# A change to a kernel

A Trainium2 kernel in raw Bass. Each change is traced through the code before it is run; then its result is given, and at the end why.

## The inputs

From the reference program:

~~~python
kernel_name = 'mk_seq_postln_d1_jaxref_r8_bbe017'
_drawn_inputs = setup_inputs
def setup_inputs(seed: int=0):
    np.random.seed(seed)
    _w = jnp.asarray
    def _L0_attn_setup():
        import jax, jax.numpy as jnp
        import numpy as np
        B, L, D_IN, D_OUT, H = (4, 256, 128, 128, 16)
        DH = D_OUT // H
        EPS = 1e-06
        def _rmsnorm(x, w):
            var = jnp.mean(jnp.square(x), axis=-1, keepdims=True)
            return x * jax.lax.rsqrt(var + EPS) * w
        key = jax.random.key(seed)
        ks = jax.random.split(key, 12)
        s_in = 1.0 / np.sqrt(D_IN)
        s_out = 1.0 / np.sqrt(D_OUT)
        return {'x': jax.random.normal(ks[0], (B, L, D_IN), jnp.float32), 'Wq': jax.random.normal(ks[1], (D_OUT, D_IN), jnp.float32) * s_in, 'Wk': jax.random.normal(ks[2], (D_OUT, D_IN), jnp.float32) * s_in, 'Wv': jax.random.normal(ks[3], (D_OUT, D_IN), jnp.float32) * s_in, 'Wg': jax.random.normal(ks[4], (D_OUT, D_IN), jnp.float32) * s_in, 'Wb': jax.random.normal(ks[5], (D_OUT, D_IN), jnp.float32) * s_in, 'Wa': jax.random.normal(ks[6], (H, D_IN), jnp.float32) * s_in, 'dt_bias': jnp.ones((H,), jnp.float32), 'A_log': jnp.log(jax.random.uniform(ks[7], (H,), jnp.float32, 0.001, 16.0)), 'norm_w': jnp.ones((DH,), jnp.float32), 'Wo': jax.random.normal(ks[8], (D_OUT, D_OUT), jnp.float32) * s_out, 'bo': jnp.zeros((D_OUT,), jnp.float32)}
    _L0_attn_in = _L0_attn_setup()
    def _L0_ffn_setup():
        import jax, jax.numpy as jnp
        import numpy as np
        S, B, H, I, E = (64, 2, 128, 352, 8)
        key = jax.random.key(seed)
        ks = jax.random.split(key, 5)
        return {'hidden_states': jax.random.normal(ks[0], (S, B, H), dtype=jnp.float32), 'router_w': jax.random.normal(ks[1], (E, H), dtype=jnp.float32) * 0.02, 'gate_w': jax.random.normal(ks[2], (E, I, H), dtype=jnp.float32) * 0.02, 'up_w': jax.random.normal(ks[3], (E, I, H), dtype=jnp.float32) * 0.02, 'down_w': jax.random.normal(ks[4], (E, H, I), dtype=jnp.float32) * 0.02}
    _L0_ffn_in = _L0_ffn_setup()
    _d = {'L0_attn_x': _L0_attn_in['x'], 'L0_attn_Wq': _L0_attn_in['Wq'], 'L0_attn_Wk': _L0_attn_in['Wk'], 'L0_attn_Wv': _L0_attn_in['Wv'], 'L0_attn_Wg': _L0_attn_in['Wg'], 'L0_attn_Wb': _L0_attn_in['Wb'], 'L0_attn_Wa': _L0_attn_in['Wa'], 'L0_attn_dt_bias': _L0_attn_in['dt_bias'], 'L0_attn_A_log': _L0_attn_in['A_log'], 'L0_attn_norm_w': _L0_attn_in['norm_w'], 'L0_attn_Wo': _L0_attn_in['Wo'], 'L0_attn_bo': _L0_attn_in['bo'], 'L0_ffn_router_w': _L0_ffn_in['router_w'], 'L0_ffn_gate_w': _L0_ffn_in['gate_w'], 'L0_ffn_up_w': _L0_ffn_in['up_w'], 'L0_ffn_down_w': _L0_ffn_in['down_w']}
    _x0 = _d['L0_attn_x']
    _d['L0_attn_x'] = jax.random.normal(jax.random.fold_in(jax.random.key(seed), 1), (16, 512, 128), dtype=_x0.dtype)
    del _x0
    return _d
def setup_inputs(seed=0):
    import zlib
    import numpy as np
    out = dict(_drawn_inputs(seed))
    spreads = {'L0_attn_dt_bias': (1.0, 0.6), 'L0_attn_norm_w': (1.0, 0.2), 'L0_attn_bo': (0.0, 0.1)}
    factors = {'L0_ffn_router_w': 6.232,
     'L0_ffn_gate_w': 5.903,
     'L0_ffn_up_w': 5.862,
     'L0_ffn_down_w': 5.863}
    for name, (base, spread) in spreads.items():
        noise = np.random.default_rng([zlib.crc32(name.encode()), seed]).standard_normal(out[name].shape)
        drawn = base * np.exp(spread * noise) if base else spread * noise
        out[name] = jnp.asarray(drawn.astype(out[name].dtype))
    for name, factor in factors.items():
        out[name] = (out[name] * factor).astype(out[name].dtype)
    return out
~~~

## The kernel

This version passes the check below. Parts that the changes do not touch are left out, as marked.

~~~python
from contextlib import ExitStack
import concourse.bass as bass
from concourse import mybir
F32 = mybir.dt.float32
I32 = mybir.dt.int32
ALU = mybir.AluOpType
ACT = mybir.ActivationFunctionType
AX = mybir.AxisListType.X
P = 128
NB, L, D = 16, 512, 128
H, DH = 16, 8
T, C = 32, 4
NW, NCH = L // T, T // C
WN = NB * T
NN = NB * NCH
TW = WN // P
NT = NW * TW
E, I = 8, 352
# ... lines 19 to 30 left out
def block_kernel(nc, t):
    ctx = ExitStack()
    with ctx:
# ... lines 34 to 57 left out
        logits = sb("logits", [P, NT, E])
        token = logits[:, :, :].rearrange("p t e -> p (t e)")[:, 0:NT]
# ... lines 60 to 85 left out
        v_s = sa("v_s", [P, WN])
# ... lines 87 to 93 left out
        z_h = sa("z_h", [P, 2 * T])
        z_relu, z_log = sa("z_relu", [P, 2 * T]), sa("z_log", [P, 2 * T])
# ... lines 96 to 107 left out
        q_norm = [sa(f"q_norm{n}", [P, 2 * T]) for n in range(3)]
# ... lines 109 to 113 left out
        y_sq = sa("y_sq", [P, DH, 2 * T])
        y_rms = sa("y_rms", [P, 2 * T])
        y_n = sa("y_n", [P, DH, 2 * T])
# ... lines 117 to 120 left out
        psum = ctx.enter_context(nc.psum_tensor("banks", [P, 8, WN], F32))
        pb = [psum[:, n, :] for n in range(8)]
        chain_ps, y_ps, post_ps = pb[0:2], pb[2:4], pb[4]
        pre_ps = psum[:, 5:8, :]
        d_last = pre_ps[:, 0, :].rearrange("p (n j c) -> p n j c", j=C, c=NCH)
        s_const, s_setup, s_neg_a = sem("s_const"), sem("s_setup"), sem("s_neg_a")
        s_wk, s_early, s_zero, s_head = sem("s_wk"), sem("s_early"), sem("s_zero"), sem("s_head")
        s_xct = [sem(f"s_xct{n}") for n in range(2)]
        s_xres, s_fold = sem("s_xres"), sem("s_fold")
        s_kst, s_qst, s_vst, s_bst, s_zst, s_yst = (sem(f"s_{n}st") for n in "kqvbzy")
        s_kld, s_qld, s_vld, s_bld, s_zld, s_yld = (sem(f"s_{n}ld") for n in "kqvbzy")
        act, dve, pool, pe = (Steps(sem(f"s_{n}")) for n in ("act", "dve", "pool", "pe"))
        att.close()
        gate_up_we = sb("gate_up_we", [P, E, 2, I])
        down_we = sb("down_we", [P, IC, E, D])
        NR, NX, NV, NG, NH, NO = 32, 4, 24, 6, 3, 12
        PE_TAIL, ACT_TAIL, DVE_TAIL = 6, 4, 6
        w_tile = [sb(f"w_tile{n}", [P, I + IC * P]) for n in range(NG)]
        xs_t = [sb(f"xs_t{n}", [P, P]) for n in range(NX)]
        silu = two("silu", [P, IC * P])
        hid = [sb(f"hid{n}", [P, IC * P]) for n in range(NH)]
        res2_sq = two("res2_sq", [P, D + 1])
        var2, rstd2 = sb("var2", [P, NF]), sb("rstd2", [P, NF])
        xs = [sb(f"xs{n}", [P, D + 1]) for n in range(TA)]
        res2 = [sb(f"res2_{n}", [P, D + 1]) for n in range(TA)]
        xs += [sb(f"xs{n}", [P, D + 1]) for n in range(TA, NR)]
        res2 += [sb(f"res2_{n}", [P, D + 1]) for n in range(TA, NV)]
        rows_out = [sb(f"rows_out{n}", [P, D]) for n in range(NO)]
        side = pre_ps[:, 2, :]
        tail_cand, tail_before = (side[:, n:n + TW * E].rearrange("p (t e) -> p t e", e=E) for n in (2 * P, 2 * P + TW * E))
        tail_top, tail_place = side[:, 3 * P:3 * P + TW], side[:, 3 * P + TW:3 * P + 2 * TW]
        down_mean = side[:, 3 * P + 2 * TW:3 * P + 2 * TW + IC * E]
        cand, before = (chain_ps[1 - n][:, 2 * P:2 * P + TW * E].rearrange("p (t e) -> p t e", e=E) for n in range(2))
        top, place_f = (chain_ps[1 - n][:, 3 * P:3 * P + TW] for n in range(2))
        s_iota, s_wexp = sem("s_iota"), sem("s_wexp")
        s_table_a, s_table_b, s_fill, s_pad = sem("s_table_a"), sem("s_table_b"), sem("s_fill"), sem("s_pad")
        s_sorted_a, s_sorted = sem("s_sorted_a"), sem("s_sorted")
        s_xs, s_scat = [sem(f"s_xs{n}") for n in range(NR)], [sem(f"s_scat{n}") for n in range(NO)]
        s_w = [sem(f"s_w{n}") for n in range(NG)]
        s_wpad, s_wmean, s_wdown = sem("s_wpad"), sem("s_wmean"), sem("s_wdown")
        s_xturn, s_xt, s_gate, s_up, s_silu, s_hid, s_down, s_sum, s_var, s_rstd, s_norm = (
            sem(f"s_{n}") for n in ("xturn", "xt", "gate", "up", "silu", "hid", "down", "sum", "var2", "rstd2", "norm"))
        down_ps = pb[1:3]
        def turn_ps(tile):
            return pb[0] if tile < TA or tile % 2 == 0 else pb[7]
        def g_ps(tile):
            return pb[5] if tile < TA or tile % 2 == 0 else pb[3]
        def u_ps(tile):
            return pb[6] if tile < TA or tile % 2 == 0 else pb[4]
        def same_bank(tile):
# ... lines 171 to 176 stand in the diff
        def end_of(r):
            return end_at[2] if r == WA else end_at[r % 2]
        n_table_a, n_steps_a, n_table_b = 14, 16, 18
        def table_a(eng, k):
            v = nc.vector
            at = 64
            counts, shifted, whole, ends = (side[0:1, at + n * E:at + (n + 1) * E] for n in range(4))
            past = side[0:1, at + 4 * E:at + 4 * E + TA * E].rearrange("p (s e) -> p s e", e=E)
            row, expert_ps = (side[0:1, at + 4 * E + TA * (E + n):at + 4 * E + TA * (E + n + 1)] for n in range(2))
            over_s = lambda x: x.unsqueeze(1).to_broadcast([1, TA, E])
            steps = iota_t[:, 0:TA].unsqueeze(2).to_broadcast([1, TA, E])
            if k:
                eng.wait_ge(s_table_a, k)
            else:
                eng.wait_ge(s_iota, 16)
            if k == 0:
                ins = v.tensor_copy(counts, end_of(WA)[0:1, :])
            if k == 1:
                ins = v.tensor_tensor(tiles_i[:, :], counts, region_at[0:1, :], ALU.subtract)
            if k == 2:
                ins = v.tensor_scalar(shifted.bitcast(I32), tiles_i[:, :], P.bit_length() - 1, None, ALU.logical_shift_right)
            if k == 3:
                ins = v.tensor_copy(whole, shifted.bitcast(I32))
            if k == 4:
                ins = v.tensor_tensor_scan(ends, ones[0:1, 0:E], whole, 0.0, ALU.mult, ALU.add)
            if k == 5:
                ins = v.tensor_tensor(past, over_s(ends), steps, ALU.is_le)
            if k == 6:
                ins = v.tensor_reduce(expert_f[:, 0:TA], past, AX, ALU.add)
            if k == 7:
                ins = v.tensor_reduce(expert_ps, past, AX, ALU.add)
            if k == 8:
                ins = v.tensor_scalar(coef[:, :], whole, -float(P), float(REGION), ALU.mult, ALU.add)
            if k == 9:
                ins = v.tensor_tensor(past, past, over_s(coef[:, :]), ALU.mult)
            if k == 10:
                ins = v.tensor_reduce(row, past, AX, ALU.add)
            if k == 11:
                ins = v.scalar_tensor_tensor(row, iota_t[:, 0:TA], float(P), row, ALU.mult, ALU.add)
            if k == 12:
                ins = v.scalar_tensor_tensor(row_expert[0][:, 0:TA], row, float(E), expert_f[:, 0:TA], ALU.mult, ALU.add)
            if k == 13:
                ins = v.tensor_copy(expert_at[0][:, 0:TA], expert_ps)
            if k == 14:
                ins = v.tensor_scalar(capped[:, 1:E + 1], ends, float(TA), None, ALU.min)
            if k == 15:
                ins = v.tensor_tensor(done_a[:, 0:E], capped[:, 1:E + 1], capped[:, 0:E], ALU.subtract)
            ins.then_inc(s_table_a, 1)
# ... lines 225 to 470 left out
        z_dram = z_dram[0:P * 2 * T]
# ... lines 472 to 477 left out
        class Body:
            def __init__(self, steps, eng, win, dry):
                self.steps, self.eng, self.dry = steps, eng, dry
                self.win, self.ahead, self.near, self.prv, self.old = win, win + 2, win + 1, win - 1, win - 2
                self.load, self.pre = 0 <= win + 2 < NW, 0 <= win + 1 < NW
                self.route = 0 <= win - 3 < NW - 3
# ... lines 484 to 490 left out
            def wait(self, steps, label, win):
                if not self.dry and (label, win) in steps.at:
                    self.eng.wait_ge(steps.sem, steps.at[label, win])
# ... lines 494 to 499 left out
        def pe_body(b):
# ... lines 501 to 520 left out
            def start_up():
                k_at, q_at, z_at, v_at, b_at, g_at = pb[5], pb[6], pb[7], post_ps, y_ps[0], y_ps[1]
# ... lines 523 to 540 left out
                project("k", 1, k_at, 1)
                b.wait(act, "tanh", 0)
                project("b", 4, b_at, 1)
                b.wait(act, "silu", 0)
                project("g", 3, g_at, 1)
                b.wait(act, "z_s", 0)
                project_heads("z", z_at, 1)
                b.wait(act, "kq_s", 0)
                project("q", 0, q_at, 1)
                b.wait(dve, "v_s", 0)
                project("v", 2, v_at, 1)
                b.wait(act, "k_ln", 0)
                b.wait(act, "k_sq", 1)
                k_norms(chain_ps[1], 1)
                if not b.dry:
                    b.eng.wait_ge(s_const, n_const)
                b.wait(dve, "kk3", 0)
                lag_sums("kk", 0, chain_ps[0][:, 256:512], 0, 96)
            def y_chunks(win, m):
                out = y_ps[win % 2].rearrange("p (n c) -> p c n", c=NCH)[:, 4 * m:4 * m + 4, :]
                def go():
                    for d in range(DH):
                        i = mm(out, ident[:, :], q_prod[m][:, :, d, :], start=(m == 0 and d == 0),
                               stop=(d == DH - 1), skip_group_check=True)
                    return i
                b.step(f"y{m}", win, go)
            def y_deltas():
                y = y_ps[p % 2].rearrange("p (n m) -> p n m", m=C * NCH)
                def go():
                    at = 0
                    for d in range(C):
                        size = (C - d) * NCH
                        i = mm(y[:, :, d * NCH:], ident[:, :], y_prod[:, at:at + DH * 2 * size], start=False, stop=True,
                               skip_group_check=True)
                        at += DH * 2 * size
                    return i
                b.step("y", p, go)
            def post_of(win):
                return pre_ps[:, 1, :] if win == NW - 2 else post_ps
            def residual(win):
                bank = post_of(win)
                def go():
                    mm(bank, ident[:, :], bias_o[:, :].unsqueeze(1).to_broadcast([P, TW, D]),
                       start=True, stop=False, skip_group_check=True)
                    for i in range(TW):
                        last = mm(bank[:, i * D:(i + 1) * D], x_res[:, i * P:(i + 1) * P], center[:, :],
                                  start=False, stop=False, skip_group_check=True)
                    return last
                b.wait_dma(s_xres, win + 1)
# ... lines 590 to 595 stand in the diff
                    b.wait(act, "k_ln", NW - 1)
                    b.wait(dve, "before", NW - 4)
                    b.wait(dve, "ends", NW - 4)
                if win == NW - 1:
                    b.wait(act, "logits", NW - 3)
                    b.wait(act, "y_r0", win)
                b.step("res", win, go)
            def attention(win):
                bank = post_of(win)
                def go():
                    for i in range(TW):
                        last = mm(bank[:, i * D:(i + 1) * D], ctx_t[:, i * P:(i + 1) * P], w_o[:, :],
                                  start=False, stop=True, skip_group_check=True)
                    return last
                b.wait(pool, "ctx", win)
                b.step("attn", win, go)
            def turn(win):
                def go():
                    for i in range(TW):
                        last = tr(post_of(win)[:, i * P:(i + 1) * P], x1_all[:, win * TW + i, 0:D], ident[:, :])
                    return last
                b.wait(act, "x1_3", win)
                b.step("turn", win, go)
            def router(win):
                def go():
                    for i in range(TW):
                        last = mm(post_of(win)[:, i * E:(i + 1) * E], x1_ct[:, i, :], w_r[:, :], start=True, stop=True)
                    return last
                b.wait(act, "x1_ct", win)
                b.step("router", win, go)
            def count(r):
                out = count_of(r)
                def go():
                    hot = one_hot[:, :, :].rearrange("p t e -> p (t e)")
                    last = mm(out, below[:, :], hot, start=True, stop=False, skip_group_check=True)
                    for s in range(1, TW + 1):
                        last = mm(out[:, s * E:(TW + 1) * E], ones[:, :], hot[:, 0:(TW + 1 - s) * E],
                                  start=False, stop=(s == TW), skip_group_check=True)
                    return last
                b.wait(dve, "one_hot", r)
                b.step("count", r, go)
            def y_sums(win, out):
                def go():
                    for d in range(DH):
                        mm(out, ident[:, :], y_sq[:, d, :], start=(d == 0), stop=False)
                    return mm(out, ident[:, :], q_norm[win % 3][:, :], start=False, stop=True)
                b.wait(act, "y_sq", win)
                b.step("ms", win, go)
            def late_chunks(label, first, last):
                out = y_ps[w % 2 if b.last else p % 2].rearrange("p (n c) -> p c n", c=NCH)[:, first:last, :]
                def go():
                    for d in range(DH):
                        i = mm(out, ident[:, :], q_prod[1][:, first - 4:last - 4, d, :], start=False,
                               stop=(d == DH - 1), skip_group_check=True)
                    return i
                b.wait(pool, f"q_prod{last - 1}", NW - 1)
                b.step(label, NW - 1, go)
            if b.start:
                start_up()
                return
            if b.last:
                residual(o)
                attention(o)
                b.wait(pool, "q_prod7", p)
                y_chunks(p, 1)
# ... lines 661 to 667 stand in the diff
                router(o)
                residual(p)
                b.wait(pool, "q_prod3", w)
                b.wait(act, "y_sq", w - 2)
                b.wait(dve, "y_n7", w - 2)
                y_chunks(w, 0)
                attention(p)
                late_chunks("y1", 4, 6)
                late_chunks("y1_6", 6, 7)
                turn(p)
                router(p)
                return
            if b.tail:
# ... lines 681 to 687 stand in the diff
                    expert_pe(b.eng, -3)
                    expert_pe(b.eng, -2)
                residual(p)
                if not b.dry:
                    expert_pe(b.eng, -1)
                    expert_pe(b.eng, 0)
                attention(p)
                if not b.dry:
                    expert_pe(b.eng, 1)
                count(NW - 3)
                if not b.dry:
                    expert_pe(b.eng, 2)
                turn(p)
                if not b.dry:
                    expert_pe(b.eng, 3)
                b.wait(dve, "before", NW - 3)
                b.wait(dve, "ends", NW - 3)
                count(NW - 2)
                router(p)
                if not b.dry:
                    expert_pe(b.eng, 4)
                    expert_pe(b.eng, 5)
                b.wait(dve, "before", NW - 2)
                b.wait(dve, "ends", NW - 2)
                count(NW - 1)
                return
            if b.load:
                b.wait_dma(s_xct[a % 2], a // 2 + 1)
                b.wait(act, "k_ln", a - 1)
                b.wait(act, "kq_s", a - 1)
                b.wait(dve, "k_n", a - 1)
                project("b", 4, pre_ps[:, 0, :])
                project("g", 3, pre_ps[:, 1, :])
                if w:
                    b.wait(dve, "qkd3", a - 2)
                else:
                    b.wait(dve, "v_s", 1)
                project_heads("z", zv_ps(a))
            if b.load and b.chain and w:
                b.wait(act, "y_sq", w - 2)
                b.wait(dve, "y_n7", w - 2)
                def keep_warm():
                    for _ in range(3):
                        i = mm(y_ps[w % 2], ident[:, :], x_ct[a % 2][:, :], start=True, stop=True, skip_group_check=True)
                    return i
                b.step("warm", w, keep_warm)
            if b.post:
                b.wait(pool, "q_prod7", p)
                y_chunks(p, 1)
            if b.load:
                if w == 0:
                    b.wait(dve, "z_s", 1)
                    b.wait(act, "q_sq", 0)
                    b.wait(pool, "qk3", 0)
                    lag_sums("kkqk", 0, pre_ps[:, 2, :], 96, 256)
                b.wait(act, "z_s", a)
                project("v", 2, zv_ps(a))
                b.wait(act, "tanh", a)
                project("k", 1, pre_ps[:, 0, :])
                project("q", 0, pre_ps[:, 1, :])
            if b.post:
# ... lines 749 to 761 stand in the diff
                lag_sums("kkqk", n, pre_ps[:, 2, :], 0, 320)
# ... lines 763 to 768 stand in the diff
            if b.chain:
                b.wait(pool, "q_prod3", w)
                b.wait(act, "y_sq", w - 2)
                b.wait(dve, "y_n7", w - 2)
                y_chunks(w, 0)
            if b.out:
                turn(o)
                router(o)
        def act_body(b):
            w, a, n, p, o = b.win, b.ahead, b.near, b.prv, b.old
            A = nc.scalar.activation
            def keep_delta(g):
                win, c = g // NCH, g % NCH
                to = d_keep[win % 2][:, :, :, c] if win < NW - 1 else d_last[:, :, :, c]
                b.wait(pool, "y_prod3", win - 2)
                b.step(f"d_keep{c}", win, lambda: A(to, chain_ps[(g + 1) % 2][:, P:P + 64].rearrange("p (n j) -> p n j", j=C),
                                                    ACT.Copy))
            def take(g):
                if g < 0 or g >= NN:
                    return
                win, c = g // NCH, g % NCH
                bank = chain_ps[g % 2]
                s_in = bank[:, 0:P].rearrange("p (e b d) -> p e b d", e=DH, b=2)
                to = upd[:, :, C].rearrange("p (e b d) -> p e b d", e=DH, b=2)
                b.wait(pool, "gam3", win)
                b.wait_chunks(s_prod, g + 1)
                if g < NN - 1 and not b.dry:
                    for m in range(2):
                        A(to[:, :, m, :], s_in[:, :, m, :], ACT.Copy, scale=decays[win % 2][:, m, 3, c:c + 1]).then_inc(s_dec, 1)
                if g:
                    keep_delta(g - 1)
                b.wait(pool, f"q_prod{(g - 4) % NCH}", (g - 4) // NCH)
                b.step(f"s_keep{c}", win, lambda: A(s_keep[g % 4][:, :, :].rearrange("p d n -> p n d"),
                                                    bank[:, 0:P].rearrange("p (n d) -> p n d", d=DH), ACT.Copy))
            def fill(pair):
                win, m = pair // 4, pair % 4
                if win < 0 or win >= NW:
                    return
                b.wait_chunks(s_read, 2 * (pair - 1))
                b.wait_dma(s_vld, win + 1)
                at = 2 * (pair % 2)
                b.step(f"fill{m}", win, lambda: A(prod[:, at:at + 2, :, DH],
                                                  v_h[win % 3][:, :, 2 * m:2 * m + 2].rearrange("p n c -> p c n"), ACT.Copy))
            def y_square():
                b.wait(pe, "y", p)
# ... lines 814 to 820 stand in the diff
                b.wait(act, "y_r0", p)
                b.step("y_r1", p, lambda: A(y_rms[:, :], y_rms[:, :], ACT.Exp, scale=-0.5))
            def softplus(win):
                b.wait_dma(s_zld, win + 1)
                b.wait(act, "alpha", win - 1)
                b.step("z_relu", win, lambda: A(z_relu[:, :], z_h[:, :], ACT.Relu, bias=dt_h[:, 0:1]))
                b.wait(pool, "z_sum", win - 1)
                b.step("z_abs", win, lambda: A(z_log[:, :], z_h[:, :], ACT.Abs, bias=dt_h[:, 0:1]))
                b.wait(act, "z_abs", win)
                b.step("z_exp", win, lambda: A(z_log[:, :], z_log[:, :], ACT.Exp, scale=-1.0))
                b.wait(act, "z_exp", win)
                b.step("z_ln", win, lambda: A(z_log[:, :], z_log[:, :], ACT.Ln, bias=1.0))
            def decay_of(win):
                al = a_h[win % 2][:, :, :, :]
                b.wait(pool, "z_sum", win)
                b.wait(dve, "qkd3", win - 2)
                b.wait(pool, "gam3", win - 2)
                b.step("alpha", win, lambda: A(al.rearrange("p b j c -> p (b j c)"), z_relu[:, :], ACT.Exp, scale=neg_a[:, 0:1]))
                b.wait_chunks(s_upd, NCH * (win - 1))
                b.wait(act, "alpha", win)
                b.step("decay_ends", win, lambda: A(decays[win % 2][:, :, 0:8:7, :], al[:, :, 0:4:3, :], ACT.Copy))
            def q_squares(win):
                b.wait_dma(s_qld, win + 1)
                b.wait(pe, "kkqk", win - 1 if win > 1 else None)
                b.step("q_sq", win, lambda: A(kkqk[:, :, 256:320] if win else y_sq[:, :, :],
                                              q_h[win % 2][:, :, :, :, :].rearrange("p d b j c -> p d (b j c)"), ACT.Square))
            def solve_ends(win):
                b.wait_dma(s_bld, win + 1)
                b.wait_chunks(s_mix, NCH * (win - 1))
                diag = solve[win % 2][:, :, :, :, :].rearrange("p c n i j -> p n (i j) c")[:, :, 0:16:5, :]
                b.step("solve0", win, lambda: A(diag, b_h[win % 2][:, :, :, :], ACT.Copy, scale=-1.0))
            def post_of(win):
                return pre_ps[:, 1, :] if win == NW - 2 else post_ps
            def variance(win):
                b.wait(pe, "attn", win)
                b.wait(act, "ln_ln", win - 1)
                for i in range(TW):
                    b.step(f"var{i}", win, lambda: A(post_sq[:, i, :], post_of(win)[:, i * D:(i + 1) * D], ACT.Square,
                                                     accum_out=var[:, i:i + 1]))
                b.wait(act, f"var{TW - 1}", win)
                b.wait(act, "x1_3", win - 1)
            def log_root(win):
                b.step("ln_ln", win, lambda: A(rstd[:, :], var[:, :], ACT.Ln, bias=ln_eps[:, 0:1], scale=1.0 / D))
                b.wait(act, "ln_ln", win)
                b.step("ln_r", win, lambda: A(rstd[:, :], rstd[:, :], ACT.Exp, scale=-0.5))
            def x1(win):
                at = win * TW
                if win < NW - 1:
                    b.wait(act, "ln_r", win)
# ... lines 870 to 878 left out
            def router_logits(win):
                at = win * TW
                b.wait(pe, "router", win)
                b.step("logits", win, lambda: A(logits[:, at:at + TW, :],
                                                post_of(win)[:, 0:TW * E].rearrange("p (i e) -> p i e", i=TW), ACT.Copy))
            def start_up():
# ... lines 885 to 927 left out
                b.step("kq_s", 1, lambda: A(kq_s[:, :, :], pre_ps[:, 0:2, :], ACT.Copy))
# ... lines 929 to 985 left out
            if b.load:
# ... lines 987 to 990 left out
                b.step("silu", a, lambda: A(gate[a % 5][:, :], pre_ps[:, 1, :], ACT.Silu))
                b.wait_dma(s_bst, a)
                b.step("tanh", a, lambda: A(beta[:, :], pre_ps[:, 0, :], ACT.Tanh, scale=0.5))
# ... lines 994 to 1004 left out
            if b.pre:
                decay_of(n)
                q_squares(n)
            if b.load:
                b.wait(pe, "v", a)
                b.wait_dma(s_vst, a)
                b.step("v_s", a, lambda: A(v_s[:, :], zv_ps(a), ACT.Copy, scale=-1.0))
# ... lines 1012 to 1014 left out
            if b.load:
                b.wait(dve if a > 2 else pool, "k_n", a - 1)
                b.wait(pe, "q", a)
                b.step("k_sq", a, lambda: A(k_sq[:, :], pre_ps[:, 0, :], ACT.Square))
                b.wait_dma(s_qst, a)
                b.step("kq_s", a, lambda: A(kq_s[:, 1, :], pre_ps[:, 1, :], ACT.Copy))
# ... lines 1021 to 1026 left out
            if b.load:
                b.wait(pe, "nk", a)
                b.step("k_ln", a, lambda: A(k_sq[:, :], pre_ps[:, 1, :], ACT.Ln))
# ... lines 1030 to 1034 left out
            if b.pre:
# ... lines 1036 to 1049 left out
        def pool_body(b):
# ... lines 1051 to 1177 left out
            if b.pre:
# ... lines 1179 to 1191 left out
            if b.pre:
# ... lines 1193 to 1202 left out
            if b.pre:
# ... lines 1204 to 1217 left out
            if b.pre:
# ... lines 1219 to 1231 left out
            if b.pre:
# ... lines 1233 to 1247 left out
            if b.pre:
# ... lines 1249 to 1259 left out
        def dve_body(b):
            w, a, n, p, o = b.win, b.ahead, b.near, b.prv, b.old
            v = nc.vector
            ps, al, dk, qd = pre_ps[:, 2, :], a_h[n % 2], decays[n % 2], qkd[n % 2]
# ... lines 1264 to 1267 left out
            def y_n_part(i, parts=1):
                b.step(f"y_n{i + parts - 1}", p, lambda: v.tensor_tensor(
                    y_n[:, i:i + parts, :], y_ps[p % 2][:, i * 2 * T:(i + parts) * 2 * T].rearrange("p (e n) -> p e n", e=parts),
                    y_rms[:, :].unsqueeze(1).to_broadcast([P, parts, 2 * T]), ALU.mult))
# ... lines 1272 to 1277 left out
            def route_part(r, k):
                cand_r, before_r, top_r, place_r = (cand, before, top, place_f) if r < NW - 3 else (
                    tail_cand, tail_before, tail_top, tail_place)
                over_t = lambda x: x.unsqueeze(2).to_broadcast([P, TW, E])
                over_e = lambda x: x.unsqueeze(1).to_broadcast([P, TW, E])
                part_logits = logits[:, r * TW:(r + 1) * TW, :]
                hot = one_hot[:, 0:TW, :]
                if k == 0:
                    b.wait(act, "logits", r)
                    b.step("top", r, lambda: v.tensor_reduce(top_r, part_logits, AX, ALU.max))
                if k == 1:
                    b.wait(dve, "top", r)
                    b.step("best", r, lambda: v.tensor_tensor(cand_r, part_logits, over_t(top_r), ALU.is_equal))
                if k == 2:
                    b.wait(dve, "best", r)
                    b.step("cand", r, lambda: v.scalar_tensor_tensor(cand_r, cand_r, -float(E),
                                                                     over_e(iota_e[:, :]), ALU.mult, ALU.add))
                if k == 3:
                    b.wait(dve, "cand", r)
                    b.step("first", r, lambda: v.tensor_reduce(low[:, :], cand_r, AX, ALU.min))
                if k == 4:
                    b.wait(dve, "first", r)
                    b.step("one_hot", r, lambda: v.tensor_tensor(hot, cand_r, over_t(low[:, :]), ALU.is_equal))
                if k == 5:
                    b.wait(pe, "count", r)
                    b.wait(dve, "ends", r - 1)
                    b.step("before", r, lambda: v.tensor_tensor(
                        before_r, count_of(r)[:, 0:TW * E].rearrange("p (t e) -> p t e", e=E),
                        over_e(end_of(r)[:, :]), ALU.add))
                if k == 6:
                    b.step("ends", r, lambda: v.tensor_tensor(end_of(r + 1)[:, :], count_of(r)[:, TW * E:(TW + 1) * E],
                                                              end_of(r)[:, :], ALU.add))
                if k == 7:
                    b.wait(dve, "before", r)
                    b.step("mine", r, lambda: v.tensor_tensor(before_r, before_r, hot, ALU.mult))
                if k == 8:
                    b.wait(dve, "mine", r)
                    b.step("place_f", r, lambda: v.tensor_reduce(place_r, before_r, AX, ALU.add))
                if k == 9:
                    b.wait(dve, "place_f", r)
                    b.step("place", r, lambda: v.tensor_copy(place[:, r * TW:(r + 1) * TW], place_r))
            def start_up():
# ... lines 1320 to 1325 left out
                b.step("v_s", 0, lambda: v.tensor_scalar(v_s[:, :], post_ps, -1.0, None, ALU.mult))
# ... lines 1327 to 1333 left out
                b.step("v_s", 1, lambda: v.tensor_scalar(v_s[:, :], post_ps, -1.0, None, ALU.mult))
# ... lines 1335 to 1344 left out
                b.wait(pe, "kk", 0)
                b.wait(act, "silu", 1)
                kkd_ps, u1_ps = y_ps[1][:, 0:96], y_ps[1][:, 96:480].rearrange("p (n j c) -> p n j c", j=3, c=NCH)
                u2_ps = y_ps[0][:, 0:256].rearrange("p (n j c) -> p n j c", j=2, c=NCH)
                u3_ps = y_ps[0][:, 256:384].rearrange("p (n j c) -> p n j c", j=1, c=NCH)
                for d in range(1, C):
                    mul(f"kkd{d}", lag(kkd_ps, lag_at[d], d), lag(chain_ps[0][:, 256:352], lag_at[d], d),
                        (a_h[0][:, :, 1:4, :], decays[0][:, :, 4:7:2, :], decays[0][:, :, 5:6, :])[d - 1])
                b.wait_dma(s_bld, 1)
                for label, d, u in (("u1", 1, u1_ps), ("u1_s", 1, u1), ("u2", 2, u2_ps), ("u3", 3, u3_ps)):
                    size = (C - d) * NCH
                    b.wait(dve, f"kkd{d}", 0)
                    mul(label, u[:, :, :, :].rearrange("p (e b) j c -> p e b (j c)", b=2),
                        bh[:, :, d:C, :].rearrange("p (e b) j c -> p e b (j c)", b=2),
                        kkd_ps[:, lag_at[d]:lag_at[d] + 2 * size].rearrange("p (b n) -> p b n", b=2).unsqueeze(1)
                        .to_broadcast([P, DH, 2, size]))
                b.wait(dve, "u2", 0)
                mul("u_far", u_tmp[:, :, 0, :], u2_ps[:, :, 1, :], u1[:, :, 0, :])
                mul("solve1", sv[:, :, 4:16:5, :], u1_ps[:, :, :, :], bh[:, :, 0:3, :])
                b.wait(dve, "u_far", 0)
                b.wait(dve, "u3", 0)
                mul("u3_a", u3_ps[:, :, 0, :], u3_ps[:, :, 0, :], u_tmp[:, :, 0, :], ALU.subtract)
                b.wait(dve, "u3_a", 0)
                mul("u_near", u_tmp[:, :, :, :], u1_ps[:, :, 1:3, :], u1[:, :, 0:2, :])
                b.wait(dve, "u_near", 0)
                mul("u2_a", u2_ps[:, :, :, :], u2_ps[:, :, :, :], u_tmp[:, :, :, :], ALU.subtract)
                b.wait(dve, "u2_a", 0)
                mul("u_last", u_tmp[:, :, 0, :], u2_ps[:, :, 0, :], u1[:, :, 2, :])
                mul("solve2", sv[:, :, 8:16:5, :], u2_ps[:, :, :, :], bh[:, :, 0:2, :])
                b.wait(dve, "u_last", 0)
                mul("u3_b", u3_ps[:, :, 0, :], u3_ps[:, :, 0, :], u_tmp[:, :, 0, :], ALU.subtract)
                b.wait(dve, "u3_b", 0)
                mul("solve3", sv[:, :, 12, :], u3_ps[:, :, 0, :], bh[:, :, 0, :])
            def first_queries(k):
                b.wait(pe, "kkqk", 0)
                if k == 0:
                    b.step("q_norm", 0, lambda: v.tensor_scalar(q_norm[0][:, :], ps[:, 256:320], DH * DH * RMS_EPS, None,
                                                                ALU.mult))
                    b.step("qkd0", 0, lambda: v.tensor_copy(qkd[0][:, 0:64], ps[:, 96:160]))
                else:
                    at, dk0 = lag_at[k], decays[0]
                    by0 = (a_h[0][:, :, 1:4, :], dk0[:, :, 4:7:2, :], dk0[:, :, 5:6, :])
                    b.step(f"qkd{k}", 0, lambda: v.tensor_tensor(lag(qkd[0], at + 64, k), lag(ps, at + 160, k), by0[k - 1],
                                                                 ALU.mult))
            def early(c):
                if b.post and c == 3:
                    b.wait_dma(s_yst, p)
                if b.pre and c == 4:
                    b.wait(pool, "gam3", n)
# ... lines 1394 to 1400 stand in the diff
                    last_between(c, k)
                    return
                if w == 0 and c == 2 and 0 <= k < 4:
# ... lines 1404 to 1415 stand in the diff
                if b.post and (c, k) in y_n_at:
                    y_n_part(y_n_at[c, k])
                if b.pre and c == 4 and 0 <= k < 3:
                    if k == 0:
                        b.wait(pe, "kkqk", n)
                    kkd_part(k + 1)
                if b.load and c == 5 and k == 0:
# ... lines 1423 to 1429 stand in the diff
                    b.step("qkd0", n, lambda: v.tensor_copy(qd[:, 0:64], ps[:, 96:160]))
                if b.pre and c == 6 and 1 <= k < 4:
                    qkd_part(k)
            def last_between(c, k):
                r = w - 3
                if c == 2 and 0 <= k:
                    route_part(r, k)
                if c == 3 and 0 <= k < 3:
                    route_part(r, 5 + k)
                if c == 3 and k == 4:
                    b.wait(act, "y_r1", p)
                    y_n_part(0, 2)
                if c == 4 and -1 <= k < 2:
                    y_n_part(4 + 2 * k, 2)
                if c == 5 and k == 0:
                    route_part(r, 8)
                if c == 5 and 1 <= k:
                    table_a_part(k - 1)
                if c == 6 and 0 <= k:
                    table_a_part(4 + k)
                if c == 7 and k == 0:
                    route_part(r, 9)
                if c == 7 and 1 <= k < 3:
                    table_a_part(8 + k)
            def table_a_part(k):
                if not b.dry:
                    table_a(b.eng, k)
            def last_outputs():
                e = b.eng
                if not b.dry:
                    e.wait_ge(s_delta, NN)
                    for k in range(11, n_table_a):
                        table_a(e, k)
                    pads(e)
                b.wait(act, f"d_keep{NCH - 1}", p)
                b.wait(pe, "y", p - 1)
                at, from_q = 0, 0
                for d in range(C):
                    size = (C - d) * NCH
                    b.step(f"y_prod{d}", p, lambda: v.tensor_tensor(
                        y_prod[:, at:at + DH * 2 * size].rearrange("p (e b n) -> p e b n", e=DH, b=2),
                        d_last[:, :, 0:C - d, :].rearrange("p (e b) j c -> p e b (j c)", b=2),
                        qkd[p % 2][:, from_q:from_q + 2 * size].rearrange("p (b n) -> p b n", b=2).unsqueeze(1)
                        .to_broadcast([P, DH, 2, size]), ALU.mult))
                    at, from_q = at + DH * 2 * size, from_q + 2 * size
                if not b.dry:
                    for k in range(n_table_a, n_steps_a):
                        table_a(e, k)
                    centre_down(e)
                b.wait(act, "y_r1", p)
                b.wait_dma(s_yst, p)
                b.step("y_n7", p, lambda: v.tensor_tensor(
                    y_n[:, :, :], y_ps[p % 2].rearrange("p (e n) -> p e n", e=DH),
                    y_rms[:, :].unsqueeze(1).to_broadcast([P, DH, 2 * T]), ALU.mult))
                for k in range(5):
                    route_part(NW - 3, k)
# ... lines 1486 to 1488 left out
                for k in range(5, 10):
                    route_part(NW - 3, k)
                for k in range(5):
                    route_part(NW - 2, k)
# ... lines 1493 to 1495 left out
                for k in range(5, 10):
                    route_part(NW - 2, k)
                if not b.dry:
                    expert_dve(e, 4)
                for k in range(5):
                    route_part(NW - 1, k)
                if not b.dry:
                    expert_dve(e, 5)
                for k in range(5, 10):
                    route_part(NW - 1, k)
# ... lines 1506 to 1568 left out
        def sp_body(b):
# ... lines 1570 to 1597 left out
            def v_store(win, by):
                b.wait(by, "v_s", win)
                b.wait_dma(s_vld, win)
                e.dma_start(spread(v_dram), v_s[:, :].rearrange("p (b n) -> p b n", b=NB // 2)).then_inc(s_vst, 16)
# ... lines 1602 to 1797 left out
def kernel(**inputs):
# ... lines 1799 to 1809 left out
    arrays = {
        "x_ct": x.reshape(NB, NW, T, D).transpose(3, 1, 0, 2).reshape(D, NW, WN),
        "x_tc": x.reshape(TW, NB // TW, NW, T, D).transpose(2, 1, 3, 0, 4).reshape(NW, P, TW * D),
        "w_q": a["L0_attn_Wq"].T, "w_k": a["L0_attn_Wk"].T, "w_v": a["L0_attn_Wv"].T,
        "w_g": a["L0_attn_Wg"].T, "w_b": a["L0_attn_Wb"].T, "w_a": a["L0_attn_Wa"].T,
        "w_o": a["L0_attn_Wo"].T, "w_r": a["L0_ffn_router_w"].T,
# ... lines 1816 to 1838 left out
    y = r.results[0]["out_0"].reshape(NW, TW, NB // TW, T, D)
    return _np.ascontiguousarray(y.transpose(1, 2, 0, 3, 4).reshape(NB, L, D))
~~~

## The check

Each version is built for the chip and then run in the instruction-level simulator with its race detector on. The run must end, and the outputs must be finite and agree with the reference within bounds. A version can fail by a data race, a semaphore race, a deadlock, NaN or inf, wrong values, a read of memory that it has not written, or a refusal by the build. The simulator fills memory that was never written with NaN and refuses most reads of bytes that still belong to an earlier tile.

## Change 1, to the kernel above

~~~diff
--- before.py
+++ after.py
@@ -171,6 +171,10 @@
             return tile - 1 if tile < TA else tile - 2
         def zv_ps(win):
             return post_ps if win == 2 else pre_ps[:, 2, :]
+        def mean_squares(win):
+            if win < NW - 2:
+                return post_ps[:, 2 * P:2 * P + 2 * T]
+            return pre_ps[:, 2, 0:2 * T] if win == NW - 2 else post_ps[:, 0:2 * T]
         def count_of(r):
             bank = post_ps if r < NW - 4 else pre_ps[:, 1, :] if r == NW - 4 else side
             return bank[:, 0:(TW + 1) * E]
@@ -590,6 +594,7 @@
                 if win == 0 and not b.dry:
                     b.eng.wait_ge(s_fold, n_fold)
                 if win < NW - 2:
+                    b.wait(act, "y_r0", win + 1)
                     b.wait(act, "logits", win - 1)
                     b.wait(dve, "ends", min(win - 1, NW - 5))
                 if win == NW - 2:
@@ -661,7 +666,7 @@
                 b.wait(pool, "y_prod3", p)
                 y_deltas()
                 b.wait(dve, "qkd3", w)
-                y_sums(p, pre_ps[:, 2, 0:2 * T])
+                y_sums(p, mean_squares(p))
                 turn(o)
                 b.wait(act, "k_ln", NW - 1)
                 count(w - 3)
@@ -681,7 +686,7 @@
                 late_chunks("y1_7", 7, 8)
                 b.wait(dve, "y_prod3", p)
                 y_deltas()
-                y_sums(p, post_ps[:, 0:2 * T])
+                y_sums(p, mean_squares(p))
                 if not b.dry:
                     b.wait(act, "d_keep7", p)
                     b.wait(act, "logits", NW - 2)
@@ -749,13 +754,13 @@
                 b.wait(pool, "y_prod3", p)
                 y_deltas()
                 b.wait(dve, "qkd3", n - 1)
-                b.wait(act, "v_s", a)
-                y_sums(p, pre_ps[:, 2, 0:2 * T])
-            if b.route:
-                count(w - 3)
+                b.wait(act, "v_s", 2)
+                if p == NW - 2:
+                    b.wait(act, "v_s", a)
+                b.wait(act, "logits", w - 3)
+                y_sums(p, mean_squares(p))
             if b.pre:
                 b.wait(act, "v_s", a)
-                b.wait(act, "y_r0", p)
                 b.wait(act, "q_sq", n)
                 b.wait(pool, "qk3", n)
                 b.wait(dve, "qkd3", n - 1)
@@ -763,6 +768,9 @@
             if b.load:
                 b.wait(act, "kq_s", a)
                 k_norms(pre_ps[:, 1, :], a)
+            if b.route:
+                b.wait(act, "y_r0", p)
+                count(w - 3)
             if b.out:
                 residual(o)
                 attention(o)
@@ -814,7 +822,7 @@
                 b.wait(pe, "ms", p - 1)
                 b.step("y_sq", p, lambda: A(y_sq[:, :, :].rearrange("p e n -> p (e n)"), y_ps[p % 2], ACT.Square))
             def y_root():
-                sums = pre_ps[:, 2, 0:2 * T] if p < NW - 1 else post_ps[:, 0:2 * T]
+                sums = mean_squares(p)
                 b.wait(pe, "ms", p)
                 b.wait(dve, "y_n7", p - 1)
                 b.step("y_r0", p, lambda: A(y_rms[:, :], sums, ACT.Ln, scale=1.0 / DH))
@@ -1394,7 +1402,7 @@
                     b.wait(pool if n > 1 else dve, "u3", n - 1)
                     b.wait(pool, "y_prod3", n - 2)
                     b.wait(pe, "ms", n - 3)
-            y_n_at = {(4, -1): 1, (4, 3): 2, (4, 4): 3, (5, -1): 4, (5, 2): 5, (5, 4): 6, (6, -1): 7}
+            y_n_at = {(4, -1): 1, (4, 3): 2, (4, 4): 3, (5, -1): 4, (5, 4): 5, (6, -1): 6, (6, 4): 7}
             def between(c, k):
                 r = w - 3
                 if b.last:
@@ -1404,12 +1412,10 @@
                     first_queries(k)
                 if b.route and c == 2 and 0 <= k:
                     route_part(r, k)
-                if b.route and c == 3 and 0 <= k < 3:
-                    route_part(r, 5 + k)
-                if b.route and c == 5 and k == 3:
-                    route_part(r, 8)
-                if b.route and c == 7 and k == 0:
-                    route_part(r, 9)
+                if b.route and c == 5 and 1 <= k < 4:
+                    route_part(r, 4 + k)
+                if b.route and c == 7 and k in (0, 2):
+                    route_part(r, 8 + k // 2)
                 if b.post and c == 3 and k == 4:
                     b.wait(act, "y_r1", p)
                     y_n_part(0)
@@ -1423,7 +1429,7 @@
                     b.wait(act, "k_r", a)
                     b.wait_dma(s_kst, a)
                     b.step("k_n", a, lambda: v.tensor_tensor(kq_s[:, 0, :], pre_ps[:, 0, :], k_sq[:, :], ALU.mult))
-                if b.pre and c == 5 and k == 1:
+                if b.pre and c == 7 and k == -1:
                     b.step("q_norm", n, lambda: v.tensor_scalar(q_norm[n % 3][:, :], ps[:, 256:320], DH * DH * RMS_EPS, None,
                                                                 ALU.mult))
                 if b.pre and c == 6 and k == 0:
~~~

### Trace

1. The diff, hunk by hunk.
   - `mean_squares(win)` is new: bank 4 (`post_ps`) columns 256:320 for win < 14, `pre_ps[:, 2, 0:64]` (bank 7) for 14, `post_ps[:, 0:64]` for 15.
   - `residual` gains `b.wait(act, "y_r0", win + 1)` when `win < NW - 2`.
   - The `y_sums` calls in the last and tail bodies take their bank from `mean_squares(p)`.
   - In the middle body, `y_sums` waits on `v_s` 2 and `logits` w-3. `count(w - 3)` leaves its place, and the `y_r0` wait before `lag_sums` goes.
   - `count(w - 3)` reappears after `k_norms`, behind `y_r0` p.
   - `y_root` reads `mean_squares(p)`.
   - On the Vector queue, `y_n` parts 5, 6 and 7 move to (5,4), (6,-1) and (6,4). Route parts 5 to 7 move to c=5, k=1..3, and parts 8 and 9 to c=7, k=0 and 2. `q_norm` moves from (5,1) to (7,-1).

2. Constants: NW = 512/32 = 16, NCH = 8, WN = 512, 2T = 64, TW = 4. For body w: a = w+2, n = w+1, p = w-1, o = w-2. Columns 256:320 fit the 512-column fp32 bank, and `mean_squares` has the same shape as the old slice.

3. Middle trip, w = 5 (p=4, o=3). Does `y_sums(4)` with `start=True` in bank 4 damage an open group? The Trainium skill's PSUM page states that such a matmul clears the written-bits of the whole bank on the quadrants written. Bank 4's earlier contents are the router output of window 2, whose reader is `logits` 2. The new `b.wait(act, "logits", w - 3)` waits for that read. The following `count(2)` and `residual(3)` open with `start=True` of their own, so no later accumulation depends on the cleared bits.

4. Does `count(2)` (columns 0:40) run against the Scalar read of the sums in the same bank? `b.wait(act, "y_r0", p)` stands directly before it. `residual(3)` then waits on `y_r0` 4, `logits` 2 and `ends` 2. `y_sums(4)` is earlier in that Tensor body, so `y_r0` 4 can be reached. The middle trip is ordered.

5. First trips. At w=0, `zv_ps(2)` is `post_ps`, so window 2's `z` and `v` lie in bank 4. At w=1, `y_sums(0)` waits on `v_s` 2, the last Scalar read of that projection. `residual(0)` comes at w=2, after `y_sums(1)`, and its wait on `y_r0` 1 is reachable.

6. Does the removed `y_r0` wait expose `lag_sums` into bank 7? For p < 14 the sums are no longer in bank 7. The last ordinary body is w=14, with p=13, and it uses bank 4. That hole is absent.

7. Can the moved `count` and route parts form a cycle in ordinary bodies? At (5,1) the Vector queue waits on `count` w-3, which needs `nk` a issued and `y_r0` p done. The Vector queue has already passed `y_r1` p at (3,4) and `k_r` a at (5,0), and `one_hot` was made at c=2. Nothing in these printed waits points back to a Vector step after (5,1).

8. `q_norm` at (7,-1) reads `ps[:,256:320]` in bank 7 after `qkd3` n at (6,3). The next body's `project_heads("z", zv_ps(a))` waits on `qkd3` a-2, which is that same window. Previously `q_norm` preceded that step, and now it follows it. So `qkd3` alone no longer covers this read. The Tensor queue's matmuls for chunk 7 may supply the order, but their placement is in left-out lines. This remains a possible race, undecided by what is printed.

9. The `y_n` table still has parts 1 to 7, each once. Slot (6,4) exists: the last body maps c=6 to `table_a_part(4 + k)` and c=7, k=1 to part 9, so parts 4 to 8 use k=0..4.

10. Now the last body. Which w is it? Its `count(w - 3)` has to precede the tail's `count(NW - 3)`, and `late_chunks` labels NW-1 while choosing `y_ps[w % 2]`. So w = 15, p = 14, o = 13, a = 17.

11. The Tensor program there begins:
    `if b.last: residual(o); attention(o); b.wait(pool, "q_prod7", p); y_chunks(p, 1)`,
    and only afterwards `y_deltas()`, the wait on `qkd3` w and `y_sums(p, mean_squares(p))`.
    `residual(13)` satisfies `win < NW - 2` (13 < 14), so it executes `b.wait(act, "y_r0", 14)`.

12. Who makes `y_r0` 14? `y_root` in the Scalar body with p=14 does `b.wait(pe, "ms", p)` and then `b.step("y_r0", p, ...)`. `ms` 14 is the step made by `y_sums(14)`. In the printed code that call occurs only in the last body, after `residual(13)`. The ordinary branch would need w=15, but the last branch returns first.

13. Could `wait` drop the request because the label is unknown? It emits whenever `(label, win) in steps.at`. Existing waits already point across engines to steps of the same body, such as the Tensor wait on `y_r0` p and the Scalar wait on `ms` p. The `dry` flag serves to know these places before emission. `("y_r0", 14)` is an ordinary Scalar step, so it is in the table and the wait is real.

14. Could the Tensor queue pass the wait? The skill's TensorE page allows only a weight load to be pulled ahead; matmuls start in program order. `ms` 14 therefore cannot precede `res` 13. The cycle is: Tensor at `residual(13)` needs Scalar `y_r0` 14; Scalar at `y_root` needs Tensor `ms` 14; `ms` 14 lies behind `residual(13)`.

15. Is another increment able to raise the Scalar count to that value? `Steps` holds one semaphore per engine with positions in program order. Later Scalar steps lie behind the blocked `y_r0` 14, so the value stays short.

16. Do the tail and window 14 share this? `residual(14)` takes the `win == NW - 2` branch, and `residual(15)` waits on `y_r0` 15 after `y_sums(15)` in the tail. Both lie after the stall and carry no such cycle. w=14 is sound: `residual(12)` waits on `y_r0` 13, and `y_sums(13)` is already issued.

17. Ranking. The cycle of steps 11 to 14 occurs on every schedule at w=15. The `q_norm` read of step 8 would come earlier in time, but only if unseen lines leave it unordered. The certain fault decides: the forecast is that the kernel stops in its last window, with the Tensor and Scalar queues each waiting on the other.

Verdict before the run: it deadlocks (chance of passing: 4 in 100).

### Result

The version failed with a data race.

~~~text
PsumBankConflict: PSUM bank conflict (core 0): DVE READ(banks) and the earlier PE WRITE(banks) both use PSUM bank 7, partitions 0-31, and nothing orders them: the earlier instruction is PE instruction #67 and engine DVE is only synchronized with PE instructions through #56.
Prior Instruction I-2831 :  PE Matmult wait:S[s_dve]>=36 out=[dt.float32@banks_set+3584:[[4096, 16], [32, 16], [1, 8], [8, 4]]] in=[dt.float32@x_ct1_set:[[512, 128], [1, 512]], dt.float32@w_a_set:[[16, 128], [1, 16]]] start_tensor_calc=True stop_tensor_calc=True tile_size=(128, 32) tile_position=(0, 0)  update:S[s_pe]++1
Current Instruction I-12595 : DVE TensorScalarPtr out=[dt.float32@q_norm1_set:[[64, 128], [1, 64]]] in=[dt.float32@banks_set+3840:[[4096, 128], [1, 64]], 0.000064] op0=AluOpType.mult reverse0=False op1=AluOpType.bypass reverse1=False apply_transpose=False is_tensor_scalar_addr=False is_scalar_tensor_tensor=False is_tensor_tensor_scan=False negate_second_output=False  update:S[s_dve]++1
~~~

## Trying a fix

Step 8: DVE's bank 7 read at column 256 (3840 = 3584 + 256) is `q_norm` 1; PE's z projection for window 3 waits only on `qkd3` 1. `lag_sums` and last-body `y_sums` wait on `qkd3` too, which alone no longer covers this read. Steps 11 to 14's cycle needs `residual(13)` freed; `mean_squares(14)` avoids bank 4.

~~~diff
--- before.py
+++ after.py
@@ -595,5 +595,6 @@
                     b.eng.wait_ge(s_fold, n_fold)
                 if win < NW - 2:
-                    b.wait(act, "y_r0", win + 1)
+                    if win < NW - 3:
+                        b.wait(act, "y_r0", win + 1)
                     b.wait(act, "logits", win - 1)
                     b.wait(dve, "ends", min(win - 1, NW - 5))
@@ -667,4 +668,5 @@
                 y_deltas()
                 b.wait(dve, "qkd3", w)
+                b.wait(dve, "q_norm", w)
                 y_sums(p, mean_squares(p))
                 turn(o)
@@ -725,5 +727,5 @@
                 project("g", 3, pre_ps[:, 1, :])
                 if w:
-                    b.wait(dve, "qkd3", a - 2)
+                    b.wait(dve, "q_norm", a - 2)
                 else:
                     b.wait(dve, "v_s", 1)
@@ -765,4 +767,5 @@
                 b.wait(pool, "qk3", n)
                 b.wait(dve, "qkd3", n - 1)
+                b.wait(dve, "q_norm", n - 1)
                 lag_sums("kkqk", n, pre_ps[:, 2, :], 0, 320)
             if b.load:
~~~

Each next bank 7 writer now follows the late `q_norm` read, which belongs to the preceding body, so no cycle is visible. `residual(13)` no longer needs `y_r0` 14, while `y_r0` 13 is already awaited before `count(11)`. The remaining risk is the left-out Scalar order: the added `logits` wait before `y_sums` would stall if `y_root` came first. Earlier Vector use of those logits makes this unlikely. Chance of passing: 77 in 100.

The patched version passed the check.

The run confirms the patched version as a whole, which was not run on a chip. It cures the race and keeps `q_norm` at (7,-1). "waits only on `qkd3` 1" is false: `k_ln`, `kq_s` and `k_n` 2 also stand there. At w=0 the `lag_sums` wait names `q_norm` 0, a read of the same body that was not moved and that the wait on `qkd3` 0 already covers. The `lag_sums` wait is spare in the other bodies too, w=14 included: the wait on `y_prod3` p before it already covers that read. The forecast guessed at left-out Scalar order. No hunk was tested alone.

## Why change 1 failed

A counted wait covers Vector steps up to the named one, none after it; that follows from the steps' single counter in queue order. Before the change `q_norm` stood at (5,1), ahead of `qkd3` on that queue, so waiting for the latter covered both reads.

A chip could be harmed: the Trainium skill's PSUM page says a Tensor write and a Vector read of one bank and quadrant at once collide with wrong data. Without overlap, `q_norm` could still read z values.

The trace in hindsight. Step 8 found the right pair but left it as "undecided by what is printed", supposing that "The Tensor queue's matmuls for chunk 7 may supply the order". The printed guards before `project_heads("z", zv_ps(a))` are `s_xct`, `k_ln`, `kq_s`, `k_n` and `qkd3`. The two on Vector name steps at (5,0) and (6,3), both before (7,-1), so the move had visibly taken the read out of its guard.

Step 17 then ranked the fault of w=15 above one met between bodies w=0 and w=1, so the verdict named the deadlock where the run met the race first.

The cycle of steps 11 to 14 follows from the printed code, but no run reached it: the race came first, and the patched version drops that wait through `if win < NW - 3:`.

To carry over. When a change moves a read later on its queue, list the waits before the next writer of that memory (in PSUM, also before the next access to that bank by another engine, reads included) and, unless a draining barrier stands between, check that one names the read, a later compute step of that queue, or a step elsewhere that itself waited for one of these. Rank a gap found in the first bodies above a stall in the last.
